# A change to a kernel

A Trainium2 kernel in Tile. Each change is traced through the code before it is run; then its result is given, and at the end why.

## The inputs

From the reference program:

~~~python
kernel_name = 'mk_gnn_resnorm_d2_gnn_r16_6e7d3a'
~~~

The reference program's inputs, by name, type and shape:

~~~text
x: float32 [6250, 256]
src: int32 [100000]
dst: int32 [100000]
edge_attr_64: float32 [100000, 64]
L0_gnn_theta_w: float32 [256, 256]
L0_gnn_theta_b: float32 [256]
L0_gnn_phi_w: float32 [256, 256]
L0_gnn_phi_b: float32 [256]
L1_gnn_W_in: float32 [256, 256]
L1_gnn_b_in: float32 [256]
L1_gnn_W_u0: float32 [320, 256]
L1_gnn_b_u0: float32 [256]
L1_gnn_W_u1: float32 [320, 256]
L1_gnn_b_u1: float32 [256]
L1_gnn_W_ro: float32 [256, 256]
L1_gnn_b_ro: float32 [256]
~~~

## The kernel

This version passes the check below. Parts that the changes do not touch are left out, as marked.

~~~python
from contextlib import ExitStack
import concourse.bass as bass
import concourse.tile as tile
from concourse import mybir
from concourse._compat import with_exitstack
from concourse.ap import dram_disjoint_views
F32 = mybir.dt.float32
BF16 = mybir.dt.bfloat16
I32 = mybir.dt.int32
AF = mybir.ActivationFunctionType
OP = mybir.AluOpType
AX = mybir.AxisListType
PSUM = bass.MemoryType.PSUM
DRAM = bass.MemoryType.DRAM
P = 128
N = 6250
D = 256
DE = 64
E = 100000
NT = 49
K = 8
GE = P * K
NG = -(-E // GE)
EP = NG * GE
STEPS = EP // P
W = DE + 2
PAD = P * NT - 1
BIG = 1.7e38
EPS = 1e-5
BLOCKS = [56] * 13 + [54]
NB = len(BLOCKS)
FS = sum(BLOCKS)
FE = P * FS
FIRST = [sum(BLOCKS[:b]) for b in range(NB)]
PART = 7
ROWS = P * NT
SPARE = P * (NT - 1)
TROWS = ROWS + 1
EARLY = 3 * K
RAW = 40
SOON = 10
FIRM = K
AHEAD = 2 * K
KEPT = 6
SLACK = 600
def span(t):
    def near(n, off):
        p = E * (1 - (min(n, N) / N) ** 0.5) + off
        return max(b for b in range(NB) if P * FIRST[b] <= max(p, 0))
    return near(P * (t + 1), -SLACK), near(P * t, SLACK)
SPAN = [span(t) for t in range(NT)]
def raw(s):
    i = s // K * 2 + s % K
    return i if s % K < 2 and i < RAW else None
def gather_raw(nc, x, x_sb, s_r, i):
    nc.gpsimd.indirect_dma_start(out=x_sb[:, RAW - 1 - i, :], out_offset=None, in_=x,
                                 in_offset=bass.IndirectOffsetOnAxis(ap=s_r[:, i:i + 1], axis=0))
def place(t):
    return P * (t - 1) if t else SPARE + 1
# ... lines 60 to 63 left out
):
    nc = tc.nc
    const = ctx.enter_context(tc.tile_pool(name="any_const", bufs=1))
    dram = ctx.enter_context(tc.tile_pool(name="any_dram", bufs=1, space=DRAM))
    psum = ctx.enter_context(tc.tile_pool(name="any_psum", bufs=2, space=PSUM))
    jmp = const.tile([P, P], I32)
    nc.gpsimd.iota(jmp, pattern=[[1, P]], base=0, channel_multiplier=-1)
    ident = const.tile([P, P], F32)
    nc.vector.tensor_scalar(ident, jmp, 0.0, None, OP.is_equal)
    below = const.tile([P, P], F32)
    nc.vector.tensor_scalar(below, jmp, 0.0, None, OP.is_lt)
    above = const.tile([P, P], F32)
    nc.vector.tensor_scalar(above, jmp, 0.0, None, OP.is_gt)
    part_i = const.tile([P, 1], I32)
    nc.gpsimd.iota(part_i, pattern=[[0, 1]], base=0, channel_multiplier=1)
    part = const.tile([P, 1], F32)
    nc.vector.tensor_copy(part, part_i)
    col_i = const.tile([P, P], I32)
    nc.gpsimd.iota(col_i, pattern=[[1, P]], base=0, channel_multiplier=0)
    col = const.tile([P, P], BF16)
    nc.vector.tensor_copy(col, col_i)
    ones = const.tile([P, NT], F32)
    nc.vector.memset(ones, 1.0)
    eps = const.tile([P, 1], F32)
    nc.vector.memset(eps, EPS)
    low = const.tile([P, D], F32)
    nc.vector.memset(low, -BIG)
    rows = nc.dram_tensor("any_rows", [EP, W], F32, kind="Internal").ap()
    ways = dram_disjoint_views(rows, K)
    S = dram.tile([EP, D], F32, name="S_any")
    table = [dram.tile([N, D], F32, name=f"any_table{r}") for r in range(3)]
    carry = [dram.tile([P + 1, D], F32, name=f"any_carry{r}") for r in range(3)]
    for r in range(3):
        nc.scalar.dma_start(carry[r][P:P + 1, :], low[0:1, :])
    has = const.tile([P, NT], F32)
    end_i = const.tile([P, NT], I32)
    car_i = const.tile([P, NT], I32)
    lim = const.tile([P, STEPS], F32)
    lim2 = const.tile([P, P], F32)
    order = const.tile([P, STEPS, 2], I32)
    def height(t):
        return min(P, N - t * P)
    def broadcast(v, name):
        t = const.tile([P, D], F32, name=name)
        nc.scalar.dma_start(t, v.partition_broadcast(P))
        return t
    def weight(w, name):
        t = const.tile([P, 2, D], F32, name=name)
        nc.scalar.dma_start(t, w.rearrange("(k p) f -> p k f", p=P))
        return t
    tb = broadcast(th_b, "tb")
# ... lines 115 to 122 left out
    thph = const.tile([P, 2, 2, D], F32)
# ... lines 124 to 126 left out
    whe = []
    for r, w in enumerate((w_u0, w_u1)):
        t = const.tile([P, 2, D], F32, name=f"whe{r}")
# ... lines 130 to 133 left out
    with tc.tile_pool(name="any_sort1", bufs=1) as one, tc.tile_pool(name="any_sort", bufs=2) as pool:
        full = NG - 1
        rest = (E - full * GE) // K
        d_i = one.tile([P, NG, K], I32)
        s_i = one.tile([P, NG, K], I32)
# ... lines 139 to 143 left out
        d_f = one.tile([P, NG * K], F32)
        nc.vector.tensor_copy(d_f, d_i.rearrange("p g j -> p (g j)"))
        bits = one.tile([P, NG * K], I32)
        lo = one.tile([P, NG * K], BF16)
        hi = one.tile([P, NG * K], BF16)
# ... lines 149 to 152 left out
        def one_hot(g):
            cut = slice(g * K, (g + 1) * K)
            ol = pool.tile([P, K, P], BF16, name="ol")
            nc.vector.tensor_tensor(ol, col.unsqueeze(1).to_broadcast([P, K, P]),
                                    lo[:, cut].unsqueeze(2).to_broadcast([P, K, P]), OP.is_equal)
            oh = pool.tile([P, K, NT], BF16, name="oh")
            nc.vector.tensor_tensor(oh, col[:, :NT].unsqueeze(1).to_broadcast([P, K, NT]),
                                    hi[:, cut].unsqueeze(2).to_broadcast([P, K, NT]), OP.is_equal)
            return ol, oh
        hist = psum.tile([P, 512], F32, tag="a", name="hist")
# ... lines 163 to 167 left out
        cnt = one.tile([P, NT], F32)
        nc.vector.tensor_copy(cnt, hist[:, :NT])
        nc.vector.tensor_scalar(has, cnt, 0.0, None, OP.is_gt)
        incl = one.tile([P, NT], F32)
        nc.vector.tensor_tensor_scan(incl, ones, cnt, 0.0, OP.mult, OP.add)
        before = psum.tile([P, 512], F32, tag="a", name="before")
        nc.tensor.matmul(before[:, :1], above, incl[:, NT - 1:NT], start=True, stop=True)
        base0 = one.tile([P, 1], F32)
        nc.vector.tensor_copy(base0, before[:, :1])
        stop = one.tile([P, NT], F32)
        nc.vector.tensor_scalar(stop, incl, base0, None, OP.add)
        start = one.tile([P, NT], F32)
        nc.vector.tensor_sub(start, stop, cnt)
        end = one.tile([P, NT], F32)
        nc.vector.tensor_scalar(end, stop, -1.0, 0.0, OP.add, OP.max)
        nc.vector.tensor_copy(end_i, end)
        quot_i = one.tile([P, NT], I32)
        nc.vector.tensor_scalar(quot_i, end, 1.0 / STEPS, None, OP.mult)
        owner = one.tile([P, NT], F32)
        nc.vector.tensor_copy(owner, quot_i)
        fix = one.tile([P, NT], F32)
        over = one.tile([P, NT], F32)
# ... lines 190 to 195 left out
        cross = one.tile([P, NT], F32)
        nc.vector.scalar_tensor_tensor(cross, owner, float(STEPS), start, OP.mult, OP.is_gt)
        which = one.tile([P, NT], F32)
        nc.vector.scalar_tensor_tensor(which, owner, -1.0 - P, cross, OP.add, OP.mult)
        nc.vector.tensor_scalar(car_i, which, float(P), None, OP.add)
        T = pool.tile([P, K + 1, NT], F32, name="T")
        nc.vector.tensor_copy(T[:, 0, :], start)
        for g in range(NG):
            n = P if g < full else rest
            row = pool.tile([P, GE], I32, name="row")
# ... lines 206 to 208 left out
            line = pool.tile([P, K, W], F32, name="line", bufs=4)
# ... lines 210 to 216 left out
            row_lo = pool.tile([P, GE], I32, name="row_lo")
            nc.vector.tensor_scalar(row_lo, row, P - 1, None, OP.bitwise_and)
            olT = pool.tile([P, K, P], F32, name="olT")
            nc.vector.tensor_scalar(olT, row_lo.rearrange("p (q j) -> p j q", j=K), part, None, OP.is_equal)
            delta = psum.tile([P, 512], F32, tag="b", name="delta")
# ... lines 222 to 225 left out
            look = psum.tile([P, 512], F32, tag="c", name="look", bufs=4)
            for j in range(K):
                nc.tensor.matmul(look[:, j * NT:(j + 1) * NT], olT[:, j, :], T[:, j, :], start=True, stop=True)
            if g < full:
                T_next = pool.tile([P, K + 1, NT], F32, name="T")
                nc.vector.tensor_copy(T_next[:, 0, :], T[:, K, :])
                T = T_next
            rank = pool.tile([P, K], F32, name="rank")
            same = pool.tile([P, P], F32, name="same")
# ... lines 235 to 238 left out
            pick = pool.tile([P, K, NT], F32, name="pick")
            nc.vector.tensor_tensor(pick, look[:, :K * NT].rearrange("p (j t) -> p j t", j=K), oh, OP.mult)
            base = pool.tile([P, K], F32, name="base")
            nc.vector.tensor_reduce(base, pick, AX.X, OP.add)
            pos = pool.tile([P, K], I32, name="pos", bufs=4)
# ... lines 244 to 250 left out
        keep = one.tile([P, STEPS], F32)
# ... lines 252 to 254 left out
        whole = one.tile([P, 1], F32)
        nc.vector.tensor_reduce(whole, keep, AX.X, OP.min)
        last = one.tile([P, 1], I32)
        nc.vector.memset(last, -1)
        nc.sync.dma_start(last[1:, :], rows_i.rearrange("(p s) w -> p s w", p=P)[:P - 1, STEPS - 1, DE + 1:])
        link = one.tile([P, 1], F32)
# ... lines 261 to 263 left out
        link_p = psum.tile([P, 512], F32, tag="a", name="link_p")
        nc.tensor.transpose(link_p[:, :P], link.to_broadcast([P, P]), ident)
        nc.vector.tensor_copy(lim2, link_p[:, :P])
    node = ctx.enter_context(tc.tile_pool(name="any_node", bufs=1))
    h_sb = node.tile([P, NT, D], F32)
    early = ctx.enter_context(tc.tile_pool(name="any_early", bufs=1))
    for t in range(NT):
        n = height(t)
        nc.scalar.dma_start(x_sb[:n, t, :], x[t * P:t * P + n, :])
        xt = early.tile([P, 2, P], F32, name="xt", bufs=2)
        nc.scalar.dma_start(xt[:, :, :n], xT.rearrange("(k p) n -> p k n", p=P)[:, :, t * P:t * P + n])
        ps = psum.tile([P, 512], F32, tag="c", name="ps0", bufs=4)
# ... lines 276 to 278 left out
        g0 = early.tile([P, D], F32, name="g", bufs=2)
# ... lines 280 to 282 left out
    work = ctx.enter_context(tc.tile_pool(name="any_work", bufs=2))
    def edges(r):
# ... lines 285 to 287 left out
        for c in range(STEPS // K):
            run = work.tile([P, K, D], F32, name="run", bufs=2)
# ... lines 290 to 294 left out
            if r > 0:
                hr = work.tile([P, K, DE], F32, name="hr", bufs=3)
                nc.scalar.dma_start(hr, R_v[:, c * K:(c + 1) * K, :DE])
                hp = psum.tile([P, 512], F32, tag="a", name="hp")
                for q in range(K // 2):
                    nc.tensor.transpose(hp[:, q * P:(q + 1) * P], hr[:, 2 * q:2 * q + 2, :].rearrange("p s f -> p (s f)"), ident)
                hT = work.tile([P, K // 2, P], F32, name="hT")
                nc.scalar.copy(hT.rearrange("p q e -> p (q e)"), hp)
                for q in range(K // 2):
                    ps = psum.tile([P, 512], F32, tag="c", name="psh", bufs=4)
# ... lines 305 to 315 left out
        lp = psum.tile([P, 512], F32, tag="b", name="lp")
        for k in range(2):
            nc.tensor.transpose(lp[:, k * P:(k + 1) * P], prev[:, k * P:(k + 1) * P], ident)
        cT = work.tile([P, 2, P], F32, name="cT")
        for k in range(2):
            nc.vector.tensor_tensor_scan(cT[:, k, :], lim2, lp[:, k * P:(k + 1) * P], -BIG, OP.min, OP.max)
        cp = psum.tile([P, 512], F32, tag="b", name="cp")
        for k in range(2):
            nc.tensor.transpose(cp[:, k * P:(k + 1) * P], cT[:, k, :], ident)
        cs = work.tile([P, D], F32, name="cs")
        nc.vector.tensor_copy(cs, cp[:, :D])
        nc.sync.dma_start(carry[r][:P, :], cs)
    def best(r, t, n):
        m = work.tile([P, D], F32, name="m", bufs=3)
        nc.gpsimd.indirect_dma_start(out=m[:n], out_offset=None, in_=S,
                                     in_offset=bass.IndirectOffsetOnAxis(ap=end_i[:n, t:t + 1], axis=0))
        v = work.tile([P, D], F32, name="v", bufs=3)
        nc.gpsimd.indirect_dma_start(out=v[:n], out_offset=None, in_=carry[r],
                                     in_offset=bass.IndirectOffsetOnAxis(ap=car_i[:n, t:t + 1], axis=0))
        nc.vector.tensor_max(m[:n], m[:n], v[:n])
        return m
    def norm(dest, a, n):
        st = work.tile([P, nc.vector.BN_STATS_DIM], F32, name="st")
        nc.vector.bn_stats(st[:n], a)
        mv = work.tile([P, nc.vector.BN_AGGR_DIM], F32, name="mv")
        nc.vector.bn_aggr(mv[:n], st[:n])
        sd = work.tile([P, 1], F32, name="sd")
        nc.scalar.activation(sd[:n], mv[:n, 1:2], AF.Sqrt, bias=eps[:n])
        rs = work.tile([P, 1], F32, name="rs")
        nc.vector.reciprocal(rs[:n], sd[:n])
        nc.vector.tensor_scalar(dest, a, mv[:n, 0:1], rs[:n], OP.subtract, OP.mult)
    def project(a, n, w):
        tp = psum.tile([P, 512], F32, tag="b", name="tp")
        for k in range(2):
            nc.tensor.transpose(tp[:, k * P:k * P + n], a[:, k * P:(k + 1) * P], ident[:n, :n])
        aT = work.tile([P, 2, P], F32, name="aT", bufs=3)
        nc.scalar.copy(aT[:, :, :n], tp[:, :2 * P].rearrange("p (k e) -> p k e", k=2)[:, :, :n])
        ps = psum.tile([P, 512], F32, tag="c", name="psp", bufs=4)
        for k in range(2):
            nc.tensor.matmul(ps[:n, :D], aT[:, k, :n], w[:, k, :], start=(k == 0), stop=(k == 1))
        return ps[:n, :D]
    def to_table(r, t, n):
        ps = project(h_sb[:n, t, :], n, wu[r - 1])
        g1 = work.tile([P, D], F32, name="g", bufs=3)
        nc.vector.tensor_add(g1[:n], ps, bu[r - 1][:n])
        nc.scalar.dma_start(table[r][t * P:t * P + n, :], g1[:n])
# ... lines 362 to 369 left out
        ps = project(x_sb[:n, t, :], n, win_sb)
        nc.vector.tensor_add(h_sb[:n, t, :], ps, bin_sb[:n])
        to_table(1, t, n)
    for r in (1, 2):
        edges(r)
        for t in range(NT):
# ... lines 376 to 381 left out
            else:
                ps = project(h_sb[:n, t, :], n, wro_sb)
                o = work.tile([P, D], F32, name="g", bufs=3)
                nc.vector.tensor_add(o[:n], ps, bro[:n])
                nc.vector.scalar_tensor_tensor(o[:n], o[:n], 0.0, x_sb[:n, t, :], OP.max, OP.add)
                y = work.tile([P, D], F32, name="y")
# ... lines 388 to 393 left out
):
    nc = tc.nc
    const = ctx.enter_context(tc.tile_pool(name="const", bufs=1))
    dram = ctx.enter_context(tc.tile_pool(name="dram", bufs=1, space=DRAM))
    table = [dram.tile([TROWS, D], F32, name=f"table{r}") for r in range(3)]
    jmp = const.tile([P, P], I32)
    nc.gpsimd.iota(jmp, pattern=[[1, P]], base=0, channel_multiplier=-1)
    ident = const.tile([P, P], F32)
    nc.vector.tensor_scalar(ident, jmp, 0.0, None, OP.is_equal)
    every = const.tile([P, P], F32)
    nc.vector.memset(every, 1.0)
    col_i = const.tile([P, P], I32)
    nc.gpsimd.iota(col_i, pattern=[[1, P]], base=0, channel_multiplier=0)
    col_f = const.tile([P, P], F32)
    nc.vector.tensor_copy(col_f, col_i)
    part_i = const.tile([P, 1], I32)
    nc.gpsimd.iota(part_i, pattern=[[0, 1]], base=0, channel_multiplier=1)
    part = const.tile([P, 1], F32)
    nc.vector.tensor_copy(part, part_i)
    floor = const.tile([1, NB], F32)
    nc.vector.memset(floor, 0.0)
    ceil = const.tile([1, NB], F32)
# ... lines 416 to 423 left out
    ends_sb = const.tile([P, 4, NB], I32)
    fd, pd, ld, nd = (ends_sb[:, i, :] for i in range(4))
    x_sb = const.tile([P, NT, D], F32)
    wd = const.tile([P, 2, D], F32)
    wt = const.tile([P, 2, D], F32)
    s_s = const.tile([P, FS], I32)
    s_r = const.tile([P, RAW], I32)
    s_e = const.tile([P, EARLY], I32)
    whole = const.tile([P, NB], F32)
    lim = const.tile([P, FS], F32)
    breaks = const.tile([P, 1], I32)
    alike = BLOCKS.count(BLOCKS[0])
    n_i = const.tile([P, NT], I32)
    n1 = const.tile([P, NT], F32)
    at_i = const.tile([P, NB], I32)
    lane = const.tile([P, NB, BLOCKS[0] + 1], F32)
    nc.vector.memset(lane, 0.0)
    fn = const.tile([P, 2, NB], F32)
    with tc.manual_schedule(), tc.tile_pool(name="pro", bufs=2) as pro, \
            tc.tile_pool(name="pro_ps", bufs=4, space=PSUM) as pps:
        nc.sync.dma_start(wd, ph_wT.rearrange("(k p) f -> p k f", p=P))
        nc.scalar.dma_start(wt, th_wT.rearrange("(k p) f -> p k f", p=P))
        dp = pro.tile([P, 2 * FS], I32, name="dp", bufs=1)
# ... lines 447 to 454 left out
        zero = pro.tile([1, D], F32, name="zero", bufs=1)
# ... lines 456 to 459 left out
        for g in range(NT // PART):
            xg = pro.tile([P, 2, PART * P], F32, name="xg", bufs=NT // PART)
# ... lines 462 to 468 left out
        def check():
            down = pro.tile([P, FS], F32, name="down", bufs=1)
            nc.vector.tensor_tensor(down, p_s, d_s, OP.is_lt)
            downs = pro.tile([P, 1], F32, name="downs", bufs=1)
            nc.vector.tensor_reduce(downs, down, AX.X, OP.max)
            out_of = pro.tile([1, 2, NB], F32, name="out_of", bufs=1)
            nc.vector.tensor_tensor(out_of[:, 0, :], fd[0:1, :], floor, OP.is_lt)
            nc.vector.tensor_tensor(out_of[:, 1, :], fd[0:1, :], ceil, OP.is_gt)
            bad = pro.tile([1, 1], F32, name="bad", bufs=1)
            nc.vector.tensor_reduce(bad, out_of.rearrange("p a b -> p (a b)"), AX.X, OP.max)
            nc.vector.tensor_max(downs[0:1, :], downs[0:1, :], bad)
            breaks_p = pps.tile([P, 512], F32, name="breaks_p", bufs=1)
            nc.tensor.matmul(breaks_p[:, :1], every, downs, start=True, stop=True)
            nc.vector.tensor_copy(breaks, breaks_p[:, :1])
            keep = pro.tile([P, FS], F32, name="down", bufs=1)
# ... lines 484 to 489 left out
            bits = pro.tile([P, FS], I32, name="bits", bufs=1)
# ... lines 491 to 495 left out
            nc.vector.tensor_copy(fn[:, 1, :], nd)
            nc.vector.tensor_copy(lane[:, :, BLOCKS[0]:], at_i.unsqueeze(2))
            n = alike * BLOCKS[0]
            nc.vector.tensor_scalar(lane[:, :alike, :BLOCKS[0]], d_s[:, :n].rearrange("p (b s) -> p b s", s=BLOCKS[0]),
                                    1.0, None, OP.add)
            for b in range(alike, NB):
                nc.vector.tensor_scalar(lane[:, b, :BLOCKS[b]], d_s[:, FIRST[b]:FIRST[b] + BLOCKS[b]], 1.0, None, OP.add)
        for g, xg in enumerate(parts):
            g0 = pro.tile([P, PART, D], F32, name="g0", bufs=3)
            for i in range(0, PART, 2):
                w = min(2, PART - i)
                ps = pps.tile([P, 512], F32, name="ps0")
                for q in range(w):
                    for k in range(2):
                        nc.tensor.matmul(ps[:, q * D:(q + 1) * D], xg[:, k, (i + q) * P:(i + q + 1) * P], wd[:, k, :],
                                         start=(k == 0), stop=(k == 1))
                put = g0[:, i:i + w, :].rearrange("p a f -> p (a f)")
                nc.scalar.copy(put, ps[:, :w * D])
            i = 1 if g == 0 else 0
            if i:
                nc.sync.dma_start(table[0][place(0):place(0) + P, :], g0[:, 0, :])
            at = place(g * PART + i)
            nc.sync.dma_start(table[0][at:at + (PART - i) * P, :].rearrange("(a p) f -> p a f", p=P), g0[:, i:, :])
            if g == 0:
                check()
    bad = nc.values_load(breaks[0:1, 0:1], min_val=0, max_val=P)
    with tc.If(bad > 0) as cmp:
        any_order(tc, x_sb, x, xT, src, dst, he, th_wT, th_b, ph_wT, ph_b, w_in, b_in, w_u0, b_u0, w_u1, b_u1,
                  w_ro, b_ro, out)
    with cmp.Else():
        in_order(tc, locals())
@with_exitstack
def in_order(ctx: ExitStack, tc: tile.TileContext, g):
    nc = tc.nc
    table, ident, every, col_f = (g[n] for n in ("table", "ident", "every", "col_f"))
    whole, lim, s_s, fd, pd, ld, nd = (g[n] for n in ("whole", "lim", "s_s", "fd", "pd", "ld", "nd"))
    heT, xn, out = (g[n] for n in ("heT", "xn", "out"))
    s_e, head, x, x_sb, wd, s_r = (g[n] for n in ("s_e", "head", "x", "x_sb", "wd", "s_r"))
    part, n1, lane, fn = (g[n] for n in ("part", "n1", "lane", "fn"))
    ctx.enter_context(tc.manual_schedule())
    one = ctx.enter_context(tc.tile_pool(name="one", bufs=1))
    work = ctx.enter_context(tc.tile_pool(name="work", bufs=2))
    psum = ctx.enter_context(tc.tile_pool(name="psum", bufs=2, space=PSUM))
    S = [dram_disjoint_views(nc.dram_tensor(f"S{r}", [FE, D], F32, kind="Internal").ap(), 2) for r in range(3)]
    h_sb = one.tile([P, NT, D], F32, name="h_sb")
    keeps = one.tile([P, NT], F32, name="keeps")
    end_i = one.tile([P, NT], I32, name="end_i")
    eps = one.tile([P, 1], F32, name="eps")
    nc.vector.memset(eps, EPS)
    new0 = one.tile([P, D], F32, name="new0")
    def weight(w, name):
        t = one.tile([P, 2, D], F32, name=name)
        nc.scalar.dma_start(t, w.rearrange("(k p) f -> p k f", p=P))
        return t
    def line(v, name):
        t = one.tile([P, D], F32, name=name)
        nc.scalar.dma_start(t, v.rearrange("(o f) -> o f", o=1).to_broadcast([P, D]))
        return t
    th = g["wt"]
    tb = line(g["th_b"], "tb")
    pb = work.tile([P, D], F32, tag="new", name="pb", bufs=3)
    nc.scalar.dma_start(pb, g["ph_b"].rearrange("(o f) -> o f", o=1).to_broadcast([P, D]))
    wcat = one.tile([P, 2, 2 * D], F32, name="wcat")
    nc.scalar.dma_start(wcat[:, :, :D], g["w_in"].rearrange("(k p) f -> p k f", p=P))
    winT = weight(g["w_inT"], "winT")
    wu0 = weight(g["w_u0"][:D, :], "wu0")
    binT = one.tile([P, 2], F32, name="binT")
# ... lines 563 to 567 left out
    bro = line(g["b_ro"], "bro")
    whe = []
    for r, w in enumerate((g["w_u0"], g["w_u1"])):
        t = one.tile([P, 2, D], F32, name=f"whe{r}")
        nc.vector.memset(t, 0.0)
        for s in range(2):
            nc.scalar.dma_start(t[s * DE:(s + 1) * DE, s, :], w[D:, :])
        whe.append(t)
    link = one.tile([P, NB], F32, name="link")
    nc.vector.tensor_scalar(link, whole, 2.0 * BIG, -BIG, OP.mult, OP.add)
    cs = one.tile([P, KEPT, D + 2], F32, name="cs")
    nc.vector.memset(cs[:, :, D:], 1.0)
    cT = [one.tile([P, 2, P + 1], F32, name=f"cT{i}") for i in range(2)]
    nid = one.tile([P, NB], F32, name="nid")
    def lanes():
        goes = one.tile([P, NB], F32, name="goes")
        nc.vector.tensor_tensor(goes, ld, nd, OP.is_equal)
        nc.vector.tensor_mul(goes, goes, whole)
        nc.vector.tensor_scalar(goes, goes, -1.0, 1.0, OP.mult, OP.add)
        cross = one.tile([P, NB], F32, name="cross")
        nc.vector.tensor_tensor(cross, fd, pd, OP.is_equal)
        nc.vector.tensor_mul(goes, goes, cross)
        nc.vector.scalar_tensor_tensor(nid, fd, 1.0, goes, OP.add, OP.mult)
        nc.vector.tensor_scalar(nid, nid, -1.0, None, OP.add)
    def fuse(i):
        ps = psum.tile([P, 512], F32, tag="pr", name="fuse_p")
        for k in range(2):
            nc.tensor.matmul(ps[:, :D], winT[:, k, i * P:(i + 1) * P], wu0[:, k, :], start=(k == 0), stop=(k == 1))
        nc.scalar.copy(wcat[:, i, D:], ps[:, :D])
    def fuse_b():
        for b, w in ((b2, wu0), (bu1, wu1), (bro, wro)):
            ps = psum.tile([P, 512], F32, tag="pr", name="fuse_p")
            for k in range(2):
                nc.tensor.matmul(ps[:, :D], binT[:, k:k + 1].to_broadcast([P, P]), w[:, k, :], start=(k == 0),
                                 stop=(k == 1))
            nc.vector.tensor_add(b, b, ps[:, :D])
        nc.vector.tensor_add(tb, tb, pb)
    def ends(t):
        b0, b1 = SPAN[t]
        top = work.tile([P, NB], F32, name="top")
        nc.vector.tensor_scalar(top[:, b0:b1 + 1], fn[:, 0, b0:b1 + 1], float(-P * t), None, OP.add)
        ps = psum.tile([P, 512], F32, tag="tp", name="ends")
        for b in range(b0, b1 + 1):
            own = work.tile([P, P], F32, tag="pick", name="here", bufs=4)
            nc.vector.tensor_scalar(own, col_f, fn[:, 1, b:b + 1], float(-P * t), OP.subtract, OP.is_gt)
            nc.vector.scalar_tensor_tensor(own, col_f, top[:, b:b + 1], own, OP.is_le, OP.mult)
            nc.tensor.matmul(ps[:, :BLOCKS[0] + 1], own, lane[:, b, :], start=b == b0, stop=b == b1)
        found = work.tile([P, 2, BLOCKS[0]], F32, name="found")
        num = work.tile([P, 2], F32, name="num")
        for i, op in enumerate((OP.is_ge, OP.is_equal)):
            nc.vector.scalar_tensor_tensor(found[:, i, :], ps[:, :BLOCKS[0]], n1[:, t:t + 1], every[:, :BLOCKS[0]], op,
                                           OP.mult, accum_out=num[:, i:i + 1])
        nc.vector.tensor_scalar(end_i[:, t:t + 1], ps[:, BLOCKS[0]:BLOCKS[0] + 1], num[:, 0:1], 0.0, OP.add, OP.max)
        nc.vector.tensor_scalar(keeps[:, t:t + 1], num[:, 1:2], 0.0, 2.0 * BIG, OP.is_gt, OP.mult)
        nc.vector.tensor_scalar(keeps[:, t:t + 1], keeps[:, t:t + 1], -BIG, None, OP.add)
    def stats(a, name):
        st = work.tile([P, nc.vector.BN_STATS_DIM], F32, name="st")
        nc.vector.bn_stats(st, a)
        mv = work.tile([P, nc.vector.BN_AGGR_DIM], F32, name="mv", bufs=4)
        nc.vector.bn_aggr(mv, st)
        sd = work.tile([P, 1], F32, name="sd", bufs=4)
        nc.scalar.activation(sd, mv[:, 1:2], AF.Sqrt, bias=eps)
        return mv, sd
    def norm(dest, a, mv, sd):
        nc.vector.reciprocal(sd, sd)
        nc.vector.tensor_scalar(dest, a, mv[:, 0:1], sd, OP.subtract, OP.mult)
    def turned(a):
        tp = psum.tile([P, 512], F32, tag="tp", name="tp")
        for k in range(2):
            nc.tensor.transpose(tp[:, k * P:(k + 1) * P], a[:, k * P:(k + 1) * P], ident)
        aT = work.tile([P, 2, P], F32, name="aT")
        nc.scalar.copy(aT.rearrange("p k e -> p (k e)"), tp[:, :2 * P])
        return aT
    def times(aT, w, n, more=None):
        ps = psum.tile([P, 512], F32, tag="pr", name="prod")
        for k in range(2):
            nc.tensor.matmul(ps[:, :n], aT[:, k, :], w[:, k, :], start=(k == 0), stop=(k == 1 and more is None))
        if more is not None:
            nc.tensor.matmul(ps[:, :n], ident, more, start=False, stop=True)
        return ps
    def sweep(r):
        tasks = {}
        def at(slot, f, *a):
            tasks.setdefault(slot, []).append((f, a))
        S_w, S_r = S[r]
        carried_in = []
        pending = []
        runs = ahead.pop(r, {})
        def sources(s, r=r, runs=runs):
            if s % K == 0:
                runs[s // K] = work.tile([P, K, D], F32, name="run", bufs=4)
            if r == 0 and raw(s) is not None:
                return
            early = r > 0 and s < EARLY
            nc.gpsimd.indirect_dma_start(
                out=runs[s // K][:, s % K, :], out_offset=None, in_=table[r][:SPARE + 1, :] if early else table[r],
                in_offset=bass.IndirectOffsetOnAxis(ap=(s_e if early else s_s)[:, s:s + 1], axis=0))
        def raw_turn(i):
            tp = psum.tile([P, 512], F32, tag="tp", name="tp")
            for q in range(4):
                nc.tensor.transpose(tp[:, q * P:(q + 1) * P], x_sb[:, RAW - 1 - 2 * i - q // 2, q % 2 * P:(q % 2 + 1) * P], ident)
            rT[i] = work.tile([P, K // 2, P], F32, tag="hT", name="rT", bufs=4)
            nc.scalar.copy(rT[i].rearrange("p k e -> p (k e)"), tp)
        def bring(i):
            hp[i] = psum.tile([P, 512], F32, tag="he", name="hp", bufs=3)
            if raw(2 * i) is None:
                c, q = divmod(i, K // 2)
                nc.scalar.copy(hp[i], runs[c][:, 2 * q:2 * q + 2, :].rearrange("p s f -> p (s f)"))
                return
            aT = rT.pop(raw(2 * i) // 2)
            for q in range(4):
                nc.tensor.matmul(hp[i][:, q // 2 * D:(q // 2 + 1) * D], aT[:, q, :], wd[:, q % 2, :],
                                 start=q % 2 == 0, stop=q % 2 == 1)
        def sources_next(s):
            sources(s, r + 1, ahead.setdefault(r + 1, {}))
        def features(c):
            hT[c] = work.tile([P, K // 2, P], F32, name="hT", bufs=4)
            nc.scalar.dma_start(hT[c].rearrange("p q e -> p (q e)"), heT[c])
        def pair(i):
            c, q = divmod(i, K // 2)
            hp[i] = psum.tile([P, 512], F32, tag="he", name="hp", bufs=3)
            early = 2 * i < EARLY
            if early:
                row = work.tile([P, 2 * P], I32, name="row")
                nc.sync.dma_start(row, head[i:i + 1, :].to_broadcast([P, 2 * P]))
                own = work.tile([P, 2 * P], F32, name="own")
                nc.vector.tensor_scalar(own, row, part, None, OP.is_equal)
            nc.tensor.matmul(hp[i], hT[c][:, q, :], whe[r - 1].rearrange("p s f -> p (s f)"), start=True,
                             stop=not early)
            if early:
                for k in range(2):
                    nc.tensor.matmul(hp[i][:, k * D:(k + 1) * D], own[:, k * P:(k + 1) * P], new0, start=False, stop=k == 1)
            if q == K // 2 - 1:
                del hT[c]
        def over_lanes(b, last):
            lp = psum.tile([P, 512], F32, tag="tp", name="lp")
            nc.tensor.transpose(lp[:, 2 * P:3 * P], link[:, b:b + 1].to_broadcast([P, P]), ident)
            lim2 = work.tile([P, P], F32, name="lim2")
            nc.scalar.copy(lim2, lp[:, 2 * P:3 * P])
            for k in range(2):
                nc.tensor.transpose(lp[:, k * P:(k + 1) * P], last[:, k * P:(k + 1) * P], ident)
            to, of = cT[b % 2], cT[(b + 1) % 2]
            def scan():
                for k in range(2):
                    nc.vector.tensor_tensor_scan(to[:, k, 1:], lim2, lp[:, k * P:(k + 1) * P],
                                                 of[:, k, P:] if b else 0.0, OP.min, OP.max)
                if b:
                    nc.scalar.copy(to[:, :, 0:1], of[:, :, P:])
                else:
                    nc.vector.memset(to[:, :, 0:1], 0.0)
            def back():
                cp = psum.tile([P, 512], F32, tag="tp", name="cp")
                for k in range(2):
                    nc.tensor.transpose(cp[:, k * P:(k + 1) * P], to[:, k, :P], ident)
                carried_in.append(b)
                nc.scalar.activation(cs[:, b % KEPT, :D], cp[:, :D], AF.Copy if r == 0 else AF.Relu)
            at(FIRST[b] + BLOCKS[b], scan)
            at(FIRST[b] + BLOCKS[b] + 1, back)
        def node(t, g, b):
            n = min(P, N - t * P)
            N1 = D + 2 if r == 0 else D
            o = {}
            def rows():
                o["m"] = work.tile([P, D], F32, name="m", bufs=7)
                i = nc.gpsimd.indirect_dma_start(
                    out=o["m"], out_offset=None, in_=S_r[:P * (FIRST[SPAN[t][1]] + BLOCKS[SPAN[t][1]]), :],
                    in_offset=bass.IndirectOffsetOnAxis(ap=end_i[:, t:t + 1], axis=0))
                for w in pending:
                    tc.add_manual_dep(i.ins, w.ins.name, mybir.DependencyInfo(
                        mybir.DependencyClass.Sync, mybir.DependencyReason.DATA), reason="rows of S")
                pending.clear()
            def picks():
                o["pick"] = []
                for blk in range(SPAN[t][0], SPAN[t][1] + 1):
                    p = work.tile([P, P], F32, tag="pick", name="pick", bufs=4)
                    nc.vector.tensor_scalar(p, col_f, nid[:, blk:blk + 1], float(-P * t), OP.subtract, OP.is_equal)
                    o["pick"].append((blk, p))
            def carried():
                assert max(carried_in) - SPAN[t][0] < KEPT
                o["v"] = psum.tile([P, 512], F32, tag="v", name="v", bufs=1)
                for blk, p in o["pick"]:
                    nc.tensor.matmul(o["v"][:, :N1], p, cs[:, blk % KEPT, :N1], start=(blk == SPAN[t][0]),
                                     stop=(blk == SPAN[t][1]))
            def x_turn():
                o["xT"] = turned(x_sb[:, t, :])
            def theta():
                o["h"] = times(o["xT"], th, D, more=tb)
            def first_a():
                no = work.tile([P, 1], F32, name="no")
                nc.vector.tensor_scalar(no, o["v"][:, D:D + 1], -1.0, BIG, OP.add, OP.mult)
                nc.vector.scalar_tensor_tensor(o["m"], o["v"][:, :D], no, o["m"], OP.add, OP.max)
            def first_b():
                nc.vector.scalar_tensor_tensor(o["m"], o["m"], keeps[:, t:t + 1], o["h"][:, :D], OP.min, OP.add)
                nc.vector.scalar_tensor_tensor(o["m"], o["m"], 0.0, x_sb[:, t, :], OP.max, OP.add)
            def first_d():
                o["mv"] = stats(o["m"], "m")
            def first_e():
                norm(x_sb[:, t, :], o["m"], *o["mv"])
                o["aT"] = turned(x_sb[:, t, :])
            def first_f():
                o["ps"] = times(o["aT"], wcat, 2 * D)
            def first_g():
                new = work.tile([P, D], F32, name="new", bufs=3) if t else new0
                nc.vector.tensor_add(new, o["ps"][:, D:], b2)
                nc.scalar.dma_start(table[1][place(t):place(t) + P, :], new)
                nc.scalar.copy(h_sb[:, t, :], o["ps"][:, :D])
            def next_a():
                nc.vector.scalar_tensor_tensor(o["m"], o["m"], keeps[:, t:t + 1], o["v"][:, :D], OP.min, OP.max)
            def next_b():
                nc.vector.tensor_add(h_sb[:, t, :], h_sb[:, t, :], o["m"])
                o["aT"] = turned(h_sb[:, t, :])
            def next_c():
                o["ps"] = times(o["aT"], wu1 if r == 1 else wro, D)
            def next_d():
                new = work.tile([P, D], F32, name="new", bufs=3) if t else new0
                nc.vector.tensor_add(new, o["ps"][:, :D], bu1)
                nc.scalar.dma_start(table[2][place(t):place(t) + P, :], new)
            def last_d():
                nc.vector.tensor_add(o["m"], o["ps"][:, :D], bro)
                nc.vector.scalar_tensor_tensor(o["m"], o["m"], 0.0, x_sb[:, t, :], OP.max, OP.add)
            def last_e():
                o["mv"] = stats(o["m"], "m")
            def last_f():
                o["y"] = work.tile([P, D], F32, name="new", bufs=3)
                norm(o["y"], o["m"], *o["mv"])
            def last_g():
                nc.scalar.dma_start(out[t * P:t * P + n, :], o["y"][:n])
            at(g, rows)
            if r == 0:
                at(max(2, g - 12), ends, t)
                at(b - 6, x_turn)
                at(b - 4, theta)
            at(b - 3, picks)
            at(b - 2, carried)
            if r == 0:
                for i, f in ((0, first_a), (1, first_b), (2, first_d), (4, first_e), (5, first_f), (7, first_g)):
                    at(b + i, f)
            else:
                for i, f in ((0, next_a), (0, next_b), (1, next_c)):
                    at(b + i, f)
                for i, f in ((3, next_d),) if r == 1 else ((3, last_d), (4, last_e), (6, last_f), (7, last_g)):
                    at(b + i, f)
        if r == 0:
            at(8, lanes)
            for i in range(2):
                at(10 + i, fuse, i)
            at(12, fuse_b)
            for i in reversed(range(NT // PART)):
                last = RAW - 1 - i * PART
                at(8 * (last // 2 - 2) + 2 if last > 5 else 2, lambda i=i: nc.sync.dma_start(
                    x_sb[:, i * PART:(i + 1) * PART, :], xn[:, i * PART:(i + 1) * PART, :]))
        gap = (8, 4, 6)[r]
        b = 0
        for t in reversed(range(NT)):
            e = FIRST[SPAN[t][1]] + BLOCKS[SPAN[t][1]]
            b = max(b + (gap if b < FS else 3), e + 4, min(e + AHEAD + 4, FS + 4))
            node(t, max(e, b - AHEAD - 4), b)
        hT, hp, rT = {}, {}, {}
        if r == 0:
            for i in range(SOON, RAW):
                gather_raw(nc, x, x_sb, s_r, i)
            raw_turn(0)
            raw_turn(1)
            bring(0)
        prev = None
        blk = 0
        for s in range(-AHEAD if r == 0 else 0, FS):
            if s + AHEAD < FS and (r == 0 or s + AHEAD >= EARLY):
                sources(s + AHEAD)
            if r < 2 and s >= FS - FIRM:
                sources_next(s - (FS - FIRM))
            if s < 0:
                continue
            c, j = divmod(s, K)
            if r > 0:
                if s == 0:
                    for i in range(4):
                        features(i)
                    pair(0)
                    pair(1)
                elif j == 0 and c + 3 < NG:
                    features(c + 3)
            if s % 2 == 0:
                if r > 0:
                    if s + 4 < FS:
                        pair(s // 2 + 2)
                    sums = hp.pop(s // 2)
                    nc.vector.tensor_add(sums, sums, runs[c][:, j:j + 2, :].rearrange("p s f -> p (s f)"))
                else:
                    if s == 0:
                        bring(1)
                    if s + 4 < FS:
                        bring(s // 2 + 2)
                    sums = hp.pop(s // 2)
                    if raw(s) is not None and raw(s) // 2 + 2 < RAW // 2:
                        raw_turn(raw(s) // 2 + 2)
            cur = runs[c][:, j, :]
            row = sums[:, s % 2 * D:(s % 2 + 1) * D]
            if s > FIRST[blk]:
                nc.vector.scalar_tensor_tensor(cur, prev, lim[:, s:s + 1], row, OP.min, OP.max)
            elif r > 0 or raw(s) is not None:
                nc.vector.tensor_copy(cur, row)
            prev = cur
            if j == K - 1 or s in (FS - 3, FS - 1):
                k = 2 if s == FS - 1 else j + 1
                to = S_w[P * FIRST[blk]:P * (FIRST[blk] + BLOCKS[blk]), :].rearrange("(p s) f -> p s f", p=P)
                at_ = s + 1 - k - FIRST[blk]
                pending.append(nc.sync.dma_start(to[:, at_:at_ + k, :], runs[c][:, j + 1 - k:j + 1, :]))
            if s == FIRST[blk] + BLOCKS[blk] - 1:
                over_lanes(blk, prev)
                blk += 1
            for f, a in tasks.pop(s, ()):
                f(*a)
        for f, a in tasks.pop(FS):
            f(*a)
        if r < 2:
            for s in range(FIRM, EARLY):
                sources_next(s)
        while tasks:
            for f, a in tasks.pop(min(tasks)):
                f(*a)
    ahead = {}
    for r in range(3):
        sweep(r)
def kernel(x, src, dst, edge_attr_64, L0_gnn_theta_w, L0_gnn_theta_b, L0_gnn_phi_w, L0_gnn_phi_b,
# ... lines 893 to 897 left out
    def laid(a, pad, first=None):
        a = np.asarray(a)[::-1]
        a = np.concatenate([a, np.full((FE - E,) + a.shape[1:], pad, a.dtype)])
        if first is not None:
            a = np.concatenate([np.full(1, first, a.dtype), a[:-1]])
        return [a[P * f:P * (f + n)].reshape((P, n) + a.shape[1:]) for f, n in zip(FIRST, BLOCKS)]
# ... lines 904 to 909 left out
    heT = np.concatenate(laid(edge_attr_64, 0), 1)
    heT = np.pad(heT, ((0, 0), (0, NG * K - FS), (0, 0)))
    heT = heT.reshape(P, NG, K // 2, 2 * DE).transpose(1, 3, 2, 0).reshape(NG, P, K // 2 * P)
    xn = np.concatenate([np.asarray(x), np.zeros((ROWS - N, D), np.float32)])
# ... lines 914 to 926 left out
    for name, a in given:
        a = np.ascontiguousarray(a)
        arrays[f"in_{name}"] = a
        args.append(nc.dram_tensor(f"in_{name}", a.shape, mybir.dt.from_np(a.dtype), kind="ExternalInput").ap())
    args.append(nc.dram_tensor("out", (N, D), F32, kind="ExternalOutput").ap())
# ... lines 932 to 936 left out
~~~

## The check

Each version is built for the chip and then run in the instruction-level simulator with its race detector on. The run must end, and the outputs must be finite and agree with the reference within bounds. A version can fail by a data race, a semaphore race, a deadlock, NaN or inf, wrong values, a read of memory that it has not written, or a refusal by the build. The simulator fills memory that was never written with NaN and refuses most reads of bytes that still belong to an earlier tile. Tile gives a tile its slot at its first write; tiles of one tag take their slots in the order in which the code first writes them, while other ready work may be reordered; a deadlock over slots is found when the kernel is built.

## Change 1, to the kernel above

~~~diff
--- before.py
+++ after.py
@@ -529,7 +529,7 @@
     nc = tc.nc
     table, ident, every, col_f = (g[n] for n in ("table", "ident", "every", "col_f"))
     whole, lim, s_s, fd, pd, ld, nd = (g[n] for n in ("whole", "lim", "s_s", "fd", "pd", "ld", "nd"))
-    heT, xn, out = (g[n] for n in ("heT", "xn", "out"))
+    heT, xTn, xn, out = (g[n] for n in ("heT", "xTn", "xn", "out"))
     s_e, head, x, x_sb, wd, s_r = (g[n] for n in ("s_e", "head", "x", "x_sb", "wd", "s_r"))
     part, n1, lane, fn = (g[n] for n in ("part", "n1", "lane", "fn"))
     ctx.enter_context(tc.manual_schedule())
@@ -568,10 +568,9 @@
     bro = line(g["b_ro"], "bro")
     whe = []
     for r, w in enumerate((g["w_u0"], g["w_u1"])):
-        t = one.tile([P, 2, D], F32, name=f"whe{r}")
-        nc.vector.memset(t, 0.0)
+        t = one.tile([P, D], F32, name=f"whe{r}")
         for s in range(2):
-            nc.scalar.dma_start(t[s * DE:(s + 1) * DE, s, :], w[D:, :])
+            nc.scalar.dma_start(t[s * DE:(s + 1) * DE, :], w[D:, :])
         whe.append(t)
     link = one.tile([P, NB], F32, name="link")
     nc.vector.tensor_scalar(link, whole, 2.0 * BIG, -BIG, OP.mult, OP.add)
@@ -606,7 +605,7 @@
         b0, b1 = SPAN[t]
         top = work.tile([P, NB], F32, name="top")
         nc.vector.tensor_scalar(top[:, b0:b1 + 1], fn[:, 0, b0:b1 + 1], float(-P * t), None, OP.add)
-        ps = psum.tile([P, 512], F32, tag="tp", name="ends")
+        ps = psum.tile([P, 512], F32, tag="tp", name="ends", bufs=1)
         for b in range(b0, b1 + 1):
             own = work.tile([P, P], F32, tag="pick", name="here", bufs=4)
             nc.vector.tensor_scalar(own, col_f, fn[:, 1, b:b + 1], float(-P * t), OP.subtract, OP.is_gt)
@@ -632,18 +631,16 @@
         nc.vector.reciprocal(sd, sd)
         nc.vector.tensor_scalar(dest, a, mv[:, 0:1], sd, OP.subtract, OP.mult)
     def turned(a):
-        tp = psum.tile([P, 512], F32, tag="tp", name="tp")
+        tp = psum.tile([P, 512], F32, tag="tp", name="tp", bufs=1)
         for k in range(2):
             nc.tensor.transpose(tp[:, k * P:(k + 1) * P], a[:, k * P:(k + 1) * P], ident)
         aT = work.tile([P, 2, P], F32, name="aT")
         nc.scalar.copy(aT.rearrange("p k e -> p (k e)"), tp[:, :2 * P])
         return aT
-    def times(aT, w, n, more=None):
+    def times(aT, w, n):
         ps = psum.tile([P, 512], F32, tag="pr", name="prod")
         for k in range(2):
-            nc.tensor.matmul(ps[:, :n], aT[:, k, :], w[:, k, :], start=(k == 0), stop=(k == 1 and more is None))
-        if more is not None:
-            nc.tensor.matmul(ps[:, :n], ident, more, start=False, stop=True)
+            nc.tensor.matmul(ps[:, :n], aT[:, k, :], w[:, k, :], start=(k == 0), stop=(k == 1))
         return ps
     def sweep(r):
         tasks = {}
@@ -663,13 +660,13 @@
                 out=runs[s // K][:, s % K, :], out_offset=None, in_=table[r][:SPARE + 1, :] if early else table[r],
                 in_offset=bass.IndirectOffsetOnAxis(ap=(s_e if early else s_s)[:, s:s + 1], axis=0))
         def raw_turn(i):
-            tp = psum.tile([P, 512], F32, tag="tp", name="tp")
+            tp = psum.tile([P, 512], F32, tag="tp", name="tp", bufs=1)
             for q in range(4):
                 nc.tensor.transpose(tp[:, q * P:(q + 1) * P], x_sb[:, RAW - 1 - 2 * i - q // 2, q % 2 * P:(q % 2 + 1) * P], ident)
             rT[i] = work.tile([P, K // 2, P], F32, tag="hT", name="rT", bufs=4)
             nc.scalar.copy(rT[i].rearrange("p k e -> p (k e)"), tp)
         def bring(i):
-            hp[i] = psum.tile([P, 512], F32, tag="he", name="hp", bufs=3)
+            hp[i] = psum.tile([P, 512], F32, tag="he", name="hp", bufs=4)
             if raw(2 * i) is None:
                 c, q = divmod(i, K // 2)
                 nc.scalar.copy(hp[i], runs[c][:, 2 * q:2 * q + 2, :].rearrange("p s f -> p (s f)"))
@@ -683,24 +680,30 @@
         def features(c):
             hT[c] = work.tile([P, K // 2, P], F32, name="hT", bufs=4)
             nc.scalar.dma_start(hT[c].rearrange("p q e -> p (q e)"), heT[c])
-        def pair(i):
-            c, q = divmod(i, K // 2)
-            hp[i] = psum.tile([P, 512], F32, tag="he", name="hp", bufs=3)
-            early = 2 * i < EARLY
-            if early:
-                row = work.tile([P, 2 * P], I32, name="row")
-                nc.sync.dma_start(row, head[i:i + 1, :].to_broadcast([P, 2 * P]))
-                own = work.tile([P, 2 * P], F32, name="own")
-                nc.vector.tensor_scalar(own, row, part, None, OP.is_equal)
-            nc.tensor.matmul(hp[i], hT[c][:, q, :], whe[r - 1].rearrange("p s f -> p (s f)"), start=True,
-                             stop=not early)
-            if early:
+        def four(u):
+            c, q = divmod(u, K // 4)
+            hp[u] = [psum.tile([P, 512], F32, tag="he", name="hp", bufs=4) for _ in range(2)]
+            early = 4 * u < EARLY
+            n = min(2, FS // 2 - 2 * u)
+            for j in range(n):
+                i = 2 * u + j
+                if early:
+                    row = work.tile([P, 2 * P], I32, name="row")
+                    nc.sync.dma_start(row, head[i:i + 1, :].to_broadcast([P, 2 * P]))
+                    own = work.tile([P, 2 * P], F32, name="own")
+                    nc.vector.tensor_scalar(own, row, part, None, OP.is_equal)
                 for k in range(2):
-                    nc.tensor.matmul(hp[i][:, k * D:(k + 1) * D], own[:, k * P:(k + 1) * P], new0, start=False, stop=k == 1)
-            if q == K // 2 - 1:
+                    at_ = slice(k * DE, (k + 1) * DE)
+                    nc.tensor.matmul(hp[u][k][:, j * D:(j + 1) * D], hT[c][at_, 2 * q + j, :], whe[r - 1][at_, :],
+                                     start=True, stop=not early)
+                if early:
+                    for k in range(2):
+                        nc.tensor.matmul(hp[u][k][:, j * D:(j + 1) * D], own[:, k * P:(k + 1) * P], new0, start=False,
+                                         stop=True)
+            if q == K // 4 - 1:
                 del hT[c]
         def over_lanes(b, last):
-            lp = psum.tile([P, 512], F32, tag="tp", name="lp")
+            lp = psum.tile([P, 512], F32, tag="tp", name="lp", bufs=1)
             nc.tensor.transpose(lp[:, 2 * P:3 * P], link[:, b:b + 1].to_broadcast([P, P]), ident)
             lim2 = work.tile([P, P], F32, name="lim2")
             nc.scalar.copy(lim2, lp[:, 2 * P:3 * P])
@@ -716,7 +719,7 @@
                 else:
                     nc.vector.memset(to[:, :, 0:1], 0.0)
             def back():
-                cp = psum.tile([P, 512], F32, tag="tp", name="cp")
+                cp = psum.tile([P, 512], F32, tag="tp", name="cp", bufs=1)
                 for k in range(2):
                     nc.tensor.transpose(cp[:, k * P:(k + 1) * P], to[:, k, :P], ident)
                 carried_in.append(b)
@@ -748,10 +751,13 @@
                 for blk, p in o["pick"]:
                     nc.tensor.matmul(o["v"][:, :N1], p, cs[:, blk % KEPT, :N1], start=(blk == SPAN[t][0]),
                                      stop=(blk == SPAN[t][1]))
-            def x_turn():
-                o["xT"] = turned(x_sb[:, t, :])
+            def x_in():
+                o["xT"] = work.tile([P, K // 2, P], F32, tag="hT", name="xT", bufs=4)[:, :2, :]
+                nc.sync.dma_start(o["xT"], xTn[:, :, t * P:(t + 1) * P])
             def theta():
-                o["h"] = times(o["xT"], th, D, more=tb)
+                o["h"] = times(o["xT"], th, D)
+            def theta_b():
+                nc.vector.tensor_add(o["h"][:, :D], o["h"][:, :D], tb)
             def first_a():
                 no = work.tile([P, 1], F32, name="no")
                 nc.vector.tensor_scalar(no, o["v"][:, D:D + 1], -1.0, BIG, OP.add, OP.mult)
@@ -795,17 +801,18 @@
             at(g, rows)
             if r == 0:
                 at(max(2, g - 12), ends, t)
-                at(b - 6, x_turn)
-                at(b - 4, theta)
-            at(b - 3, picks)
-            at(b - 2, carried)
+                at(b - 14, x_in)
+                at(b - 6, theta)
+                at(b - 1, theta_b)
+            at(b - 5, picks)
+            at(b - 4, carried)
             if r == 0:
-                for i, f in ((0, first_a), (1, first_b), (2, first_d), (4, first_e), (5, first_f), (7, first_g)):
+                for i, f in ((0, first_a), (1, first_b), (2, first_d), (4, first_e), (5, first_f), (9, first_g)):
                     at(b + i, f)
             else:
                 for i, f in ((0, next_a), (0, next_b), (1, next_c)):
                     at(b + i, f)
-                for i, f in ((3, next_d),) if r == 1 else ((3, last_d), (4, last_e), (6, last_f), (7, last_g)):
+                for i, f in ((6, next_d),) if r == 1 else ((6, last_d), (7, last_e), (9, last_f), (10, last_g)):
                     at(b + i, f)
         if r == 0:
             at(8, lanes)
@@ -816,12 +823,13 @@
                 last = RAW - 1 - i * PART
                 at(8 * (last // 2 - 2) + 2 if last > 5 else 2, lambda i=i: nc.sync.dma_start(
                     x_sb[:, i * PART:(i + 1) * PART, :], xn[:, i * PART:(i + 1) * PART, :]))
-        gap = (8, 4, 6)[r]
+        last = [FIRST[b] + BLOCKS[b] for _, b in SPAN]
         b = 0
         for t in reversed(range(NT)):
-            e = FIRST[SPAN[t][1]] + BLOCKS[SPAN[t][1]]
-            b = max(b + (gap if b < FS else 3), e + 4, min(e + AHEAD + 4, FS + 4))
-            node(t, max(e, b - AHEAD - 4), b)
+            e = last[t]
+            gap = max(6, BLOCKS[0] // last.count(e))
+            b = max(b + (gap if b < FS else 3), min(e + AHEAD + 12, FS + 4))
+            node(t, max(min(e + 8, b - 4), b - AHEAD - 4), b)
         hT, hp, rT = {}, {}, {}
         if r == 0:
             for i in range(SOON, RAW):
@@ -843,26 +851,31 @@
                 if s == 0:
                     for i in range(4):
                         features(i)
-                    pair(0)
-                    pair(1)
+                    four(0)
                 elif j == 0 and c + 3 < NG:
                     features(c + 3)
-            if s % 2 == 0:
-                if r > 0:
-                    if s + 4 < FS:
-                        pair(s // 2 + 2)
-                    sums = hp.pop(s // 2)
-                    nc.vector.tensor_add(sums, sums, runs[c][:, j:j + 2, :].rearrange("p s f -> p (s f)"))
-                else:
-                    if s == 0:
-                        bring(1)
+            if r > 0:
+                if s % 4 == 0 and s + 4 < FS:
+                    four(s // 4 + 1)
+                sums = hp[s // 4][s % 2]
+                if s % 4 < 2:
+                    n = min(2, (FS - s + 1) // 2)
+                    sums = sums.rearrange("p (a f) -> p a f", f=D)[:, :n, :]
+                    nc.vector.tensor_add(sums, sums, runs[c][:, j:j + 2 * n - 1:2, :])
+                row = hp[s // 4][s % 2][:, s % 4 // 2 * D:(s % 4 // 2 + 1) * D]
+                if s % 4 == 3:
+                    del hp[s // 4]
+            else:
+                if s == 0:
+                    bring(1)
+                if s % 2 == 0:
                     if s + 4 < FS:
                         bring(s // 2 + 2)
                     sums = hp.pop(s // 2)
                     if raw(s) is not None and raw(s) // 2 + 2 < RAW // 2:
                         raw_turn(raw(s) // 2 + 2)
+                row = sums[:, s % 2 * D:(s % 2 + 1) * D]
             cur = runs[c][:, j, :]
-            row = sums[:, s % 2 * D:(s % 2 + 1) * D]
             if s > FIRST[blk]:
                 nc.vector.scalar_tensor_tensor(cur, prev, lim[:, s:s + 1], row, OP.min, OP.max)
             elif r > 0 or raw(s) is not None:
~~~

### Trace

1. Hunks in order.
   - `in_order` also takes `xTn` from `g`.
   - `whe` shrinks from [P,2,D] to [P,D], with both 64-partition halves filled.
   - Every `tp` tile (`ends`, `turned`, `raw_turn`, `lp`, `cp`) goes from 2 slots to 1.
   - `times` loses `more`.
   - `he` goes from 3 to 4 slots.
   - `pair` becomes `four`: two banks, one per step parity.
   - `x_turn` becomes `x_in`, a DMA into tag `hT`; `theta_b` adds the bias on Vector.
   - `picks`, `carried`, `first_g`, `next_d` and `last_*` move slots.
   - `gap` comes from the number of tiles per block, and `b` and `g` change.
   - The step loop reads `hp[s // 4][s % 2]`.

2. PSUM space. Before: tp 2 + pr 2 + he 3 + v 1 = 8 banks. After: tp 1 + pr 2 + he 4 + v 1 = 8. It fits.

3. `xTn` is read as [P, 2, columns]. The signature of `gnn_kernel` and its caller are partly left out, so the name cannot be settled here. No guess is made.

4. `four`: do two row tiles meet in one bank? Matmul k contracts partitions 64k..64k+63 and writes `hp[u][k]`. The k=0 row tile only writes bank 0 and the k=1 tile only bank 1. The Trainium skill's PSUM page warns of different row tiles in one bank × quadrant; that does not occur here. `hT` and `whe` start on the same partition, 0 or 64.

5. Accumulation flags. For j=0 the start, then the `new0` matmul with start=False, complete before j=1's start. That start clears the bank's bits but not its data, so j=0's sum survives.

6. Step mapping. Bank k, half j holds step 4u+2j+k, and `row` picks bank s%2, half s%4//2. At s=0 the add takes run columns 0 and 2; at s=1, columns 1 and 3. Both come before the scan overwrites them. At the end FS=782: `four(195)` has n=1; s=780 gives n=1, slice 4:5:2; s=781 gives 5:6:2. No ungathered column is read. `four(u+1)` needs the two slots of u-1, whose last read was at step 4u-1. Closed.

7. Tag `hT` in sweep 0. `rT` lives 12 steps, with one new tile every 8. `xT` lives from b-14 to b-6, with one every 9 or more. The tile four back is about 17 steps old, so its reader is already written in the code.

8. Schedule by hand. SPAN[t][1] from the formula: t=48..43 block 0, 42..37 block 1, 36..31 block 2, 30..26 block 3, 25..21 block 4, 20..17 block 5, 16..13 block 6, 12..10 block 7, 9..7 block 8, 6..5 block 9, 4..3 block 10, then t=2, 1, 0 in blocks 11, 12, 13. Gaps are 9, 9, 9, 11, 11, 14, 14, 18, 18, 28, 28, 56, 56. Values of b: 84..129, 140..185, 196..241, 252..296, 308..352, 366..408, 422..464, 482/500/518, 536/554/572, 600/628, 656/684, 740, 796, and t=0 at 799.

9. One-slot `tp`: what is first written between `lp` and its last reader? `over_lanes(blk, prev)` writes `lp` at step 56k-1. Its scan is queued by `at(FIRST[b] + BLOCKS[b], scan)` for slot 56k, appended behind the node tasks already listed there. Any `tp` tile written in that window needs the slot while the releasing scan is still ahead in the code.

10. First case: s=56. raw(56)=14, so `raw_turn(14//2+2)` = `raw_turn(9)` runs in the step body, after `lp` of block 0 (s=55) and before the scan in slot 56. TensorE waits for Vector's scan. Vector's `tensor_copy(cur, row)` in between uses hp 28, brought at s=52. With each engine merely in its own order, the scan can still be reached. This case alone does not prove a cycle.

11. Second case: `at(max(2, g - 12), ends, t)`. For t=9, e=504, b=518+18=536, g=max(min(512,532), 516)=516, so `ends(9)` sits at slot 504. Block 8 ends at step 503, so its scan is also in slot 504, after `ends(9)`. The `ends` matmuls need the only `tp` slot, held by `lp`. The following Vector instructions read `ps[:, :BLOCKS[0]]` and stand ahead of the scan on Vector. The scan is the last reader of `lp`. The cycle is: `ends` matmul → release of `lp` → scan → Vector reads of `ends` → `ends` matmul. The Trainium skill's PSUM page states that VectorE's queue is strict FIFO. With two slots, `ends` could take the other one. The cycle closes if Vector's code order is kept, as `tc.manual_schedule()` indicates; a build that lifted the scan ahead would escape.

12. Another place: when is table 1 complete for the early gathers? t=1 has b=796, so `first_g` writes rows 0..127 (`place(1)` = 0) at slot 805. `sources_next` gathers from `table[1][:SPARE + 1]` at steps 774..781 and for 8..23 right after slot FS. Those gathers precede the write in the code, and only tile 0's rows are covered by `new0`. Formerly t=1 had b=748 and wrote at 755. The early gathers would thus read unwritten rows for any source among nodes 128..255. In sweep 1, `next_d` at 802 repeats this for table 2. This is a second fault, met only if the kernel builds and runs.

13. Tag `v`, one slot: `carried` for t=0 falls at slot 795, while t=1's `first_a` reads `v` at 796. No Vector instruction ahead of that read needs the new `v`, so engine order does not close a cycle. Tag `pr`: `prod` tiles overlap by at most two. The tail holds.

14. Weighing. Step 11 gives a slot cycle, supported by the narrower case of step 10, and it is found at build time, ahead of any execution. Step 12 gives a read of unwritten rows (seen as NaN or as an unwritten read) that follows from code order alone, but is reached only after a successful build. A pass would need both to be escaped. The forecast is a deadlock over the single `tp` slot.

Verdict before the run: it deadlocks (chance of passing: 4 in 100).

### Result

The version deadlocked.

~~~text
DeadlockException: Deadlock detected!
Tile tp_34315 (needed by I-34316, InstMatmult from kernel.py::636) is waiting for a slot of tag 'tp' (without tag= or offset=, a tile's tag is its name) of pool 'psum' (bufs=1); all of that tag's slots are held by lp_34301.
If the tiles on a line above must be live at the same time, raise bufs= for their tag or give some of them another tag.
  line 945, in kernel: with tile.TileContext(nc) as tc:
~~~

## Trying a fix

Step 11 found this: tp_34315, written at line 636 in `turned`, fits `first_e` of t=11 (b=500, slot 504), just ahead of `ends(9)`; lp_34301 is block 8's. `scan` must precede both. Step 12's late table write is mended too, with `carried` kept after `back`.

~~~diff
--- before.py
+++ after.py
@@ -725,5 +725,5 @@
                 carried_in.append(b)
                 nc.scalar.activation(cs[:, b % KEPT, :D], cp[:, :D], AF.Copy if r == 0 else AF.Relu)
-            at(FIRST[b] + BLOCKS[b], scan)
+            scan()
             at(FIRST[b] + BLOCKS[b] + 1, back)
         def node(t, g, b):
@@ -828,6 +828,6 @@
         for t in reversed(range(NT)):
             e = last[t]
-            gap = max(6, BLOCKS[0] // last.count(e))
-            b = max(b + (gap if b < FS else 3), min(e + AHEAD + 12, FS + 4))
+            gap = max(6, BLOCKS[0] // max(2, last.count(e)))
+            b = max(b + (gap if b < FS else 3), min(e + AHEAD + 12, FS + 6))
             node(t, max(min(e + 8, b - 4), b - AHEAD - 4), b)
         hT, hp, rT = {}, {}, {}
@@ -892,5 +892,5 @@
             for f, a in tasks.pop(s, ()):
                 f(*a)
-        for f, a in tasks.pop(FS):
+        for f, a in tasks.pop(FS, ()):
             f(*a)
         if r < 2:
~~~

Every `tp` tile is now fully read before the next is written. Capped gaps give t=1 b=756, so its stores at 765 and 762 precede the gathers from 774. Tile 0 gets b=788: `carried` at 784 follows `back` at 783. Slot FS may be empty, which the default covers. No bank is added. The remaining risk is a hidden fault in `four` or the `hT` tag; a pass is likelier. Chance of passing: 80 in 100.

The patched version passed the check.

The pass confirms the three edits together, the patched version was not run on a chip, and no hunk was tested alone. It cures the deadlock, but gives up the step between `over_lanes` and its scan; putting the scan first in its own slot would be another place to mend. "`scan` must precede both" is too strong: it had to precede the Vector reads of `ends(9)`, and between the two tasks it would also have released the slot. The late table write was never seen in a run.

## Why change 1 failed

A one-slot tag needs the holder's last reader to come, in its own engine's order, before any instruction that depends on the next tile of that tag or on work queued behind it. The rule comes from the refused build and from each engine's code order. Before the change there was a second `tp` slot, and `ends(9)` stood at slot 492 and `first_e` of tile 11 at slot 480, neither of them between block 8's `lp` and its scan.

For the table, rows that a gather may read have to be written earlier in the code. Tile 1's earlier place in the schedule protected that; no run showed this fault.

On a chip. The build stops while the instructions are being ordered, so no program exists and nothing reaches a chip.

The trace in hindsight. The forecast was right, and step 11 decided it with the right slot, 504, holder and releasing scan. It overlooked that `first_e` of tile 11 (500+4) comes earlier in that slot.

One count is false. Step 7: "with one every 9 or more"; tiles 1 and 0 have `b` 796 and 799, so `x_in` falls at 782 and 785, 3 apart.

Step 10's doubt is settled as far as the message goes: it does not name the `raw_turn` at step 56, so a lone waiting transpose did not stop the build there. Step 11 took it that Vector keeps code order; the result agrees. Step 3 left `xTn` open; the patched version builds and passes with it.

Step 12's second fault was not run. The patched version lacks it by the count: tile 1 gets `b` = 756 and writes at 765 and 762, before step 774.

To carry over. When a PSUM tag is cut to one slot, list every tile of that tag first written between a holder's first write and its last reader, including tasks queued earlier in the same slot. Then check whether any instruction ahead of that reader on its engine needs one of those tiles or work queued behind them.
